# A change to a kernel

A Trainium2 kernel in raw Bass. Each change is traced through the code before it is run; then its result is given, and at the end why.

## The inputs

From the reference program:

~~~python
kernel_name = 'mk_sandwich_d2_jaxref_r8_0720e9'
~~~

The reference program's inputs, by name, type and shape:

~~~text
L0_attn_h: float32 [2, 512, 256]
L0_attn_wq: float32 [2048, 256]
L0_attn_bq: float32 [2048]
L0_attn_wk: float32 [2048, 256]
L0_attn_bk: float32 [2048]
L0_attn_wv: float32 [2048, 256]
L0_attn_bv: float32 [2048]
L0_attn_wo: float32 [256, 2048]
L0_attn_bo: float32 [256]
L0_attn_ln_g: float32 [256]
L0_attn_ln_b: float32 [256]
L0_ffn_gate_W_packed: int32 [2048, 128]
L0_ffn_gate_scales: float32 [2048, 8]
L0_ffn_up_W_packed: int32 [2048, 128]
L0_ffn_up_scales: float32 [2048, 8]
L0_ffn_down_W_packed: int32 [256, 1024]
L0_ffn_down_scales: float32 [256, 64]
L1_attn_W_qkv: float32 [768, 256]
L1_attn_W_out: float32 [256, 256]
L1_ffn_lut: float32 [16]
L1_ffn_gate_idx: int32 [688, 256]
L1_ffn_up_idx: int32 [688, 256]
L1_ffn_down_idx: int32 [256, 688]
~~~

## The kernel

This version passes the check below. Parts that the changes do not touch are left out, as marked.

~~~python
from contextlib import ExitStack
import concourse.bass as bass
from concourse import mybir
ALU = mybir.AluOpType
ACT = mybir.ActivationFunctionType
AX_X = mybir.AxisListType.X
F32 = mybir.dt.float32
F16 = mybir.dt.float16
BF16 = mybir.dt.bfloat16
FP8 = mybir.dt.float8e4
I32 = mybir.dt.int32
U16 = mybir.dt.uint16
U8 = mybir.dt.uint8
P = 128
B, S, D = 2, 512, 256
TPB = S // P
KC = D // P
HEADS, DK = 16, 128
HD = HEADS * DK
LN_EPS = 1e-5
MASKED = -1e30
X_SCALE = 16.0
W_SCALE = 256.0
P_SCALE = 64.0
UNITS = B * HEADS
TRI = TPB * (TPB + 1) // 2
W_COLS = 1024
W_PIECES = HEADS + 2
GROUP = 6
LATE_LOWS = (4, 5, 7, 8, 10, 11, 13, 14, 16, 18, 20, 21)
LOWS_AT = {**{s: (s + 3,) for s in range(-1, GROUP - 3)}, **{s: (GROUP + i,) for i, s in enumerate(LATE_LOWS)}}
FIRST, OTHER = 1, 0
RESIDUAL_STEPS = (8, 9, 10, 11, 12, 13, 14, 15)
# ... lines 34 to 39 stand in the diff
                 3: (((4, 1),), ((5, 1),)), **{s: (((GROUP + i, 0),), ((GROUP + i, 1),)) for i, s in enumerate(LATE_LOWS)}}
LOW_HALVES = tuple(p for parts in LOW_HALVES_AT.values() for part in parts for p in part)
FREED_AT = {1: (2,), 2: (3,), 3: (4,), 4: (5, 6), **{s: (GROUP + i,) for i, s in enumerate(LATE_LOWS) if i}}
DONE = GROUP + HEADS
POWER_AT = (DONE + 3, DONE + 6)
HALVED = DONE + 2
MLP = 2048
M_TILES = MLP // P
NIBBLES = 2
Q_BLOCK = 32
Q_ROWS = Q_BLOCK // NIBBLES
Q_COLS = 512
Q_PIECES = 3 * MLP // Q_COLS
UNPACK_AT = {2: 3, 4: 4, 7: 5}
SCALED_AT = {0: 4, 1: 5, 3: 6, 4: 7, 5: 8, 6: 9, 8: 10, 9: 11}
HIGH_AT = {0: 3, 1: 4, 2: 5, 4: 6, 5: 7, 6: 8, 7: 9, 9: 10, 10: 11}
ENTRIES_AT = {4: 0, 6: 2, 8: 4, 11: 6}
LATE_UNTIL = 13
FP4_AS_FP8 = 64.0
DW = 1024
FT = D // P
ATT_SCALE = 16.0
CUM_EPS = 1e-9
OUT1_SCALE = (D // 16) ** -0.5
FFN_SCALE = 1 / W_SCALE
# ... lines 65 to 69 left out
DOWN_COLS = I_TILES * D
# ... lines 71 to 80 left out
A_UNITS = 2 * B
ROWS_OF = ((0, TPB), (TPB, 2 * TPB), (TPB, TPB + 2), (TPB + 2, 2 * TPB))
RUN1, RUN2, RUN3, RUN4 = 0, M_TILES, B * M_TILES, B * M_TILES + I_TILES
# ... lines 84 to 89 left out
COPIED = ((0, 0), (0, 1), (3, 0))
# ... lines 91 to 94 left out
def sandwich(nc, x_in, per_head, small_rows, bo, ropes, w1T, packed, scales, codes, lut, out):
    with ExitStack() as ctx:
        def sb(name, shape, dt):
            return ctx.enter_context(nc.sbuf_tensor(name, shape, dt))
        def sem(name):
            return ctx.enter_context(nc.semaphore(name))
        bank = [ctx.enter_context(nc.psum_tensor(f"bank{i}", [P, 512], F32)) for i in range(8)]
        acc_bank, row_bank, proj_bank, o_bank = bank[0:2], bank[2:6], bank[6], bank[7]
        S_bank, T_bank = row_bank[0:2], row_bank[2:4]
        x = sb("x", [P, B * TPB, D], F32)
        xa = sb("xa", [P, B * TPB, D], F32)
        nrm = sb("nrm", [P, B * TPB, D], F32)
        stats = sb("stats", [P, B * TPB, 6], F32)
        mv = sb("mv", [P, B * TPB, 2], F32)
        mv0 = sb("mv0", [P, TPB, 2], F32)
        std0 = sb("std0", [P, TPB], F32)
        less_mean0 = sb("less_mean0", [P, B, TPB], F32)
        square0 = sb("square0", [P, TPB], F32)
        var0 = sb("var0", [P, 4, TPB], F32)
        rstd0 = sb("rstd0", [P, 4, TPB], F32)
        shift0 = sb("shift0", [P, 4, TPB], F32)
        eps_twice = sb("eps_twice", [P, 1], F32)
        var_eps = sb("var_eps", [P, B * TPB], F32)
        minus_half = sb("minus_half", [P, B * TPB], F32)
        rstd = sb("rstd", [P, B * TPB], F32)
        shift = sb("shift", [P, B * TPB], F32)
        eps_ln = sb("eps_ln", [P, 1], F32)
        unread = sb("unread", [P, 1], F32)
        xT = sb("xT", [P, 2, S], F32)
        stage = sb("stage", [P, 4, W_COLS], F32)
        xTh = sb("xTh", [P, KC, B * S], F16)
        xTl = sb("xTl", [P, KC, B * S], F16)
# ... lines 127 to 134 left out
        ln_g, ln_b = small[:, 0:KC], small[:, KC:2 * KC]
        bias_q, bias_k, bias_v = (small[:, 2 * KC + i * HEADS:2 * KC + (i + 1) * HEADS] for i in range(3))
        bo_row = sb("bo_row", [P, D], F32)
# ... lines 138 to 142 left out
        byte = xT[:, 0, :].bitcast(U8).rearrange("p (i n) -> p i n", n=Q_COLS)
# ... lines 144 to 162 left out
        parts = sb("parts", [P, 2 * TRI * P], F16)
# ... lines 164 to 172 left out
        row_parts = [parts[:, q * (q + 1) * P:(q + 1) * (q + 2) * P].rearrange("p (k i n) -> p k i n", i=2, n=P)
# ... lines 174 to 176 left out
        G_bank, U_bank = S_bank, T_bank
# ... lines 178 to 184 left out
        idx16 = [xT[:, c, :].bitcast(F16).rearrange("p (i n) -> p i n", n=512) for c in (1, 0)]
# ... lines 186 to 193 left out
        atth = [parts[:, i * S:(i + 1) * S] for i in range(2)]
        attl = [parts[:, (2 + i) * S:(3 + i) * S] for i in range(2)]
# ... lines 196 to 253 left out
        a_y = sem("a_y")
        a_nrm = sem("a_nrm")
        d_bn0 = sem("d_bn0")
        d_var0 = sem("d_var0")
        a_std0 = sem("a_std0")
        d_rstd0 = sem("d_rstd0")
        a_mean0 = sem("a_mean0")
        a_square0 = sem("a_square0")
        g_var0 = sem("g_var0")
        g_norm0 = sem("g_norm0")
        g_mean0 = sem("g_mean0")
        d_qkl = sem("d_qkl")
        d_nrm0 = sem("d_nrm0")
        a_nrm0 = sem("a_nrm0")
        a_xa = sem("a_xa")
        d_nrm = sem("d_nrm")
        d_y = sem("d_y")
        d_vec = sem("d_vec")
# ... lines 272 to 277 stand in the diff
        d_wl = sem("d_wl")
        t_proj = sem("t_proj")
        t_v = sem("t_v")
        t_S = sem("t_S")
        t_pv = sem("t_pv")
        t_op = sem("t_op")
        a_exp = sem("a_exp")
        a_ph = sem("a_ph")
        a_qkh = sem("a_qkh")
        a_vh = sem("a_vh")
        a_oh = sem("a_oh")
        d_max = sem("d_max")
        d_rope = sem("d_rope")
        d_pl = sem("d_pl")
        d_vl = sem("d_vl")
        a_rinv = sem("a_rinv")
        d_rinv = sem("d_rinv")
        d_ol = sem("d_ol")
# ... lines 296 to 309 left out
        def of_head(h, w, c=0):
            o = w * D + c * DK
            n = D if w == 3 else DK
# ... lines 313 to 322 left out
        def event(phase, part, what):
            return EVENTS.index((phase, part, what))
# ... lines 325 to 328 left out
        def y_halves(phase, part):
            passes = [e[:2] for e in SHIFTED if e[2] == "y"]
            return sum(len(rows_of(q)) // 2 for _, q in passes[:passes.index((phase, part))])
        def x_pass(phase, part):
            return [e[:2] for e in SHIFTED if e[2] == "x"].index((phase, part))
# ... lines 334 to 337 left out
        def half_turn(phase, u):
            return B * len(TURNS) + HALF_TURNS.index((phase, u))
# ... lines 340 to 345 left out
        def pieces_of(n):
            if RUN2 <= n < RUN3:
                unit, j = B + (n - RUN2) // RUN2_HALF, (n - RUN2) % RUN2_HALF
            elif n >= RUN4:
                unit, j = B + (n - RUN4) // RUN4_HALF, (n - RUN4) % RUN4_HALF
# ... lines 351 to 363 left out
        def scaled_half(n):
            rows = slice(OTHER * TPB + n % 2 * 2, OTHER * TPB + n % 2 * 2 + 2)
            return (nrm, xa)[n // 2][:, rows, :].rearrange("p t n -> p (t n)")
        def wait_low(engine, j, half):
            if (j, half) in POOL_HALVES:
                engine.wait_ge(g_wl, POOL_HALVES.index((j, half)) + 1)
            else:
                engine.wait_ge(d_wl, LOW_HALVES.index((j, half)) + 1)
        def there(u):
            return 0 <= u < UNITS
        def head(u):
            if u < GROUP:
                return FIRST, u, u % 2
            if u < DONE:
                return OTHER, u - GROUP, u % 2
            return FIRST, u - HEADS, u % 2
        def place(b):
            return (FIRST, OTHER).index(b)
# ... lines 382 to 384 left out
        def _(sp):
# ... lines 386 to 408 left out
            for t in (0, 2):
                row = FIRST * TPB + t
# ... lines 411 to 414 left out
            load_x(OTHER)
# ... lines 416 to 436 left out
            sp.wait_ge(d_acc, B)
# ... lines 438 to 444 left out
            for part in (0, 2, 3):
                rows = row_slice(part)
                sp.wait_ge(d_x, ADDS.index((3, part)) + 1)
# ... lines 448 to 450 left out
        def _(pool):
# ... lines 452 to 454 left out
            pool.memset(eps_ln[:, :], LN_EPS).then_inc(g_const, 1)
            pool.memset(minus_half[:, :], -0.5).then_inc(g_const, 1)
            pool.memset(zerob[:, :], 0.0).then_inc(g_const, 1)
            pool.memset(eps_twice[:, :], LN_EPS ** 2).then_inc(g_const, 1)
            pool.wait_ge(g_const, 7)
            for m in (identf, identb):
                pool.affine_select(out=m[:, :], in_=m[:, :], compare_op=ALU.not_equal, fill=1.0, base=0,
                                   pattern=[[-1, P]], channel_multiplier=1).then_inc(g_ident, 1)
            pool.affine_select(out=maskb[:, :], in_=maskb[:, :], compare_op=ALU.is_ge, fill=MASKED, base=0,
                               pattern=[[-1, P]], channel_multiplier=1).then_inc(g_ident, 1)
            pool.wait_ge(g_ident, 3)
            pool.tensor_tensor(twice[:, :], identf[:, 0:HALF], identf[:, HALF:P], ALU.add).then_inc(g_twice, 1)
            def residual(i):
                b = (FIRST, OTHER)[i // TPB]
                t = b * TPB + i % TPB
                pool.wait_ge(s_bo, 16)
                pool.wait_ge(a_xa, place(b) + 1)
                pool.wait_ge(d_part, 1)
                pool.tensor_tensor(xa[:, t, :], xa[:, t, :], bo_row[:, :], ALU.add).then_inc(g_res, 1)
            def rotate(u):
                b, h, p = head(u)
                low, high = slice(0, HALF), slice(HALF, P)
                cos_a, sin_a, cos_b, sin_b = (turned[:, p, i, :] for i in range(4))
                pool.wait_ge(d_rope, 2 * u + 2)
                if u - 2 in RESIDUAL_STEPS:
                    pool.wait_ge(g_res, RESIDUAL_STEPS.index(u - 2) + 1)
                if u > 1:
                    pool.wait_ge(g_qkl, lows_of(u, 0) - 1)
                else:
                    pool.wait_ge(d_qkl, 2)
                    pool.wait_ge(g_norm0, 3)
                for w, part in enumerate((low, high)):
                    pool.tensor_tensor(rr[low, w, :], cos_a[part], sin_b[part], ALU.subtract)
                    pool.tensor_tensor(rr[high, w, :], cos_b[part], sin_a[part], ALU.add).then_inc(g_rot, 1)
            def low_qk(u):
                b, h, p = head(u)
                pool.wait_ge(g_rot, rotations(u, 1))
                pool.wait_ge(a_qkh, 2 * u + 1)
                pool.tensor_tensor(qkl[:, p, 0, :], rr[:, 0, :], qkh[:, p, 0, :], ALU.subtract).then_inc(g_qkl, 1)
                if u - 1 in POWER_AT:
                    rstd_of(0, 0, "yx"[POWER_AT.index(u - 1)])
# ... lines 496 to 508 stand in the diff
                if n < 2:
                    pool.wait_ge(s_w[j], 16)
                    pool.tensor_scalar(scaled_half(n), stage[:, j, cols], W_SCALE, None, ALU.mult).then_inc(g_scaled, 1)
                    pool.wait_ge(g_scaled, n + 1)
                else:
                    pool.wait_ge(a_scaled, n - 1)
                pool.wait_ge(a_wh, j + 1)
                pool.tensor_tensor(w_low(j)[:, cols], scaled_half(n), w_high(j)[:, cols], ALU.subtract).then_inc(g_wl, 1)
            def norms0():
                pool.wait_ge(d_var0, 1)
                pool.tensor_scalar(less_mean0[:, FIRST, :], mv0[:, :, 0], -1.0, None, ALU.mult).then_inc(g_mean0, 1)
                pool.wait_ge(g_mean0, 1)
                norm0(2 + FIRST, FIRST, mv0[:, :, 1], 1.0, LN_EPS)
                pool.wait_ge(d_nrm0, TPB)
                half_low_w(0)
                pool.wait_ge(d_xTl, KC)
                half_low_w(1)
# ... lines 526 to 543 stand in the diff
                pool.wait_ge(d_bits, 2 * (j // 2) + 2)
                if j >= 3:
                    pool.wait_ge(d_fl, j - 2)
                for c in range(NIBBLES):
                    code = bits_of(j // 2)[:, c, j % 2, :].bitcast(FP8)
                    pool.tensor_tensor(w32[j % 3][:, c, :], code, scl[:, j % 4, :], ALU.mult).then_inc(g_w32, 1)
            def low_inter(n, rows=P):
                pool.wait_ge(a_ih, n + 1)
                pool.tensor_tensor(il[n % 2][0:rows, :], inter[0:rows, n % 2, :], ih[n % 2][0:rows, :],
                                   ALU.subtract).then_inc(g_il, 1)
            def weights_of(u):
                rows = phi[u % 2][:, 1, :]
                pool.wait_ge(d_ksum, u + 1)
                pool.wait_ge(d_phi, 2 * u + 2)
                if u:
                    pool.wait_ge(d_att, u)
                pool.tensor_tensor(den, rows, k_sum, ALU.mult).then_inc(g_den, 1)
                pool.wait_ge(d_cum, u + 1)
                pool.tensor_tensor(num, rows, kv_sum, ALU.mult).then_inc(g_num, 1)
            def rstd_of(phase, part, what):
                n, rows = event(phase, part, what), row_slice(part)
                scale = 1.0 if what == "x" or (phase, part) in COPIED else ATT1_SCALE if phase == 2 else FFN_SCALE
                pool.wait_ge(d_var, n + 1)
                pool.tensor_scalar(var_eps[:, rows], mv[:, rows, 1], LN_EPS / scale ** 2, None, ALU.add).then_inc(g_var, 1)
                pool.wait_ge(g_var, n + 1)
                pool.tensor_tensor(rstd[:, rows], var_eps[:, rows], minus_half[:, rows], ALU.pow).then_inc(g_rstd, 1)
# ... lines 570 to 636 left out
        def _(act):
            for t in (1, 3):
                row = FIRST * TPB + t
# ... lines 640 to 642 left out
            def first_std0():
                act.wait_ge(d_var0, 1)
                act.activation(std0[:, :], mv0[:, :, 1], ACT.Sqrt, bias=eps_twice[:, 0:1], scale=1.0 + LN_EPS).then_inc(a_std0, 1)
            def other_spread0():
                tiles = range(OTHER * TPB, (OTHER + 1) * TPB)
                act.wait_ge(s_x[OTHER], 16)
                for t in tiles:
                    last = act.activation(xa[:, t, :], x[:, t, :], ACT.Identity, scale=-1.0 / D,
                                          accum_out=less_mean0[:, OTHER, t % TPB:t % TPB + 1])
                last.then_inc(a_mean0, 1)
                act.wait_ge(a_mean0, 1)
                for t in tiles:
                    last = act.activation(xa[:, t, :], x[:, t, :], ACT.Square, bias=less_mean0[:, OTHER, t % TPB:t % TPB + 1],
                                          accum_out=square0[:, t % TPB:t % TPB + 1])
                last.then_inc(a_square0, 1)
            def normal_x0(b, what):
                i = 1 if what == "nrm" else 2 + b
                dst, done = (nrm, a_nrm0) if what == "nrm" else (xa, a_xa)
                if b == OTHER:
                    act.wait_ge(g_wl, 2 if what == "nrm" else 4)
                act.wait_ge(g_norm0, NORM0_ORDER.index(i) + 1)
                for t in range(TPB):
                    last = act.activation(dst[:, b * TPB + t, :], x[:, b * TPB + t, :], ACT.Identity,
                                          scale=rstd0[:, i, t:t + 1], bias=shift0[:, i, t:t + 1])
                last.then_inc(done, 1)
            def normal(part, dst, src):
                return [act.activation(dst[i], src[i], ACT.Identity, scale=rstd[:, t:t + 1], bias=shift[:, t:t + 1])
                        for i, t in enumerate(rows_of(part))]
            def sums_of(phase, part):
                if (phase, part) in COPIED:
                    return [nrm[:, t, :] for t in rows_of(part)]
                if phase == 2:
                    return [side_bank[t // 2 % 2][:, t % 2 * D:t % 2 * D + D] for t in rows_of(part)]
                return [acc_bank[t // 2 % 2][:, t % 2 * D:t % 2 * D + D] for t in rows_of(part)]
            def normal_pair(t0):
                act.wait_ge(d_shift, SHIFTED.index((0, 0, "y")) + 1)
                for t in (t0, t0 + 1):
                    last = act.activation(nrm[:, t, :], nrm[:, t, :], ACT.Identity, scale=rstd[:, t:t + 1], bias=shift[:, t:t + 1])
                last.then_inc(a_y, 1)
            def normal_y(phase, part):
                act.wait_ge(d_shift, SHIFTED.index((phase, part, "y")) + 1)
                for i, last in enumerate(normal(part, [nrm[:, t, :] for t in rows_of(part)], sums_of(phase, part))):
                    if i % 2:
                        last.then_inc(a_y, 1)
            def normal_x(phase, part):
                act.wait_ge(d_shift, SHIFTED.index((phase, part, "x")) + 1)
# ... lines 689 to 695 stand in the diff
                act.activation(w_high(j), stage[:, j % 4, :], ACT.Copy, scale=W_SCALE).then_inc(a_wh, 1)
            def table(func):
                act.activation(unread[:, :], eps_ln[:, :], func)
            table(ACT.Sqrt)
            first_std0()
            high_w(0)
            act.wait_ge(d_vec, 1)
            for c in range(KC):
                act.wait_ge(t_xT, KC)
                if c == 1:
                    act.wait_ge(d_xT, 1)
                act.activation(xTh[:, c, FIRST * S:(FIRST + 1) * S], T_bank[c][:, :], ACT.Identity,
                               scale=ln_g[:, c:c + 1], bias=ln_b[:, c:c + 1]).then_inc(a_xTh, 1)
            high_w(1)
            other_spread0()
            high_w(2)
            act.wait_ge(a_square0, 1)
            for n in (2, 3):
                j, half = POOL_HALVES[n]
                act.activation(scaled_half(n), stage[:, j, half * W_COLS // 2:(half + 1) * W_COLS // 2], ACT.Copy,
                               scale=W_SCALE).then_inc(a_scaled, 1)
            def exp(u, q):
# ... lines 718 to 720 left out
                act.activation(row, row, ACT.Exp, bias=nmax[:, p, q:q + 1],
                               accum_out=psum_row[:, p, q:q + 1]).then_inc(a_exp, 1)
            def high_p(u, q):
                b, h, p = head(u)
                if q == 0:
                    act.wait_ge(d_rinv, u + 1)
                    act.activation(rscaled[:, p, :], rinv[:, p, :], ACT.Copy, scale=P_SCALE).then_inc(a_rinv, 1)
# ... lines 728 to 730 left out
                act.activation(row_parts[q][:, :, 0, :], row_bank[q][:, 0:(q + 1) * P].rearrange("p (k n) -> p k n", n=P),
                               ACT.Copy, scale=rscaled[:, p, q:q + 1]).then_inc(a_ph, 1)
# ... lines 733 to 741 left out
            def high_v(u):
                b, h, p = head(u)
                act.wait_ge(t_v, u + 1)
                act.activation(vh[:, p, :], o_bank[:, :], ACT.Copy, scale=1 / (X_SCALE * W_SCALE)).then_inc(a_vh, 1)
            def high_o(u):
# ... lines 747 to 750 left out
                act.activation(oh[:, p, :], o_bank[:, :], ACT.Identity, bias=bias_v[:, h:h + 1]).then_inc(a_oh, 1)
            def normal_x_pair(t0):
                act.wait_ge(d_shift, SHIFTED.index((0, 0, "x")) + 1)
                for t in (t0, t0 + 1):
                    last = act.activation(nrm[:, t, :], x[:, t, :], ACT.Identity, scale=rstd[:, t:t + 1], bias=shift[:, t:t + 1])
                if t0:
                    last.then_inc(a_nrm, 1)
            def step(s):
# ... lines 759 to 780 left out
                if s == -1:
                    table(ACT.Exp)
                    normal_x0(OTHER, "nrm")
# ... lines 784 to 789 left out
                if s in X0_TURN_AT:
                    high_xT0(OTHER, (X0_TURN_AT[s],))
# ... lines 792 to 800 left out
            def spread_entry(e):
                act.wait_ge(d_lut, 3)
                act.wait_ge(g_twice, 1)
                act.activation(spread[:, e, 0:HALF], twice[:, :], ACT.Copy, scale=lut_own[:, e:e + 1])
                act.activation(spread[:, e, HALF:P], twice[:, :], ACT.Copy, scale=lut_rest[:, e:e + 1]).then_inc(a_lut, 1)
            def high_fp4(j):
                w, cols = q_piece(j)
                act.wait_ge(g_w32, NIBBLES * (j + 1))
                act.activation(fh[w][:, :, cols], w32[j % 3][:, :, :], ACT.Copy, scale=W_SCALE * FP4_AS_FP8).then_inc(a_fh, 1)
            def high_xT(phase, b, cs=range(KC)):
                for c in cs:
                    act.wait_ge(t_xT, TURNS.index((phase, b)) * KC + c + 1)
                    act.activation(xTh[:, c, b * S:(b + 1) * S], turn_bank(phase, b, c)[:, :], ACT.Copy, scale=X_SCALE).then_inc(a_xTh, 1)
            def high_half(phase, u):
                act.wait_ge(t_xT, half_turn(phase, u) + 1)
                act.activation(xTh[:, :, tokens(u)], half_bank(phase, u)[:, :].rearrange("p (c n) -> p c n", n=UNIT),
                               ACT.Copy, scale=X_SCALE).then_inc(a_xTh, 1)
# ... lines 818 to 832 left out
            def gate_of(n, func, rows=P):
# ... lines 834 to 836 left out
                act.activation(gel[0:rows, n % 2, :], G_bank[n % 2][0:rows, :], func,
                               scale=1 / (X_SCALE * W_SCALE)).then_inc(a_gelu, 1)
# ... lines 839 to 846 left out
            def exponents(u):
                for w in range(2):
# ... lines 849 to 851 left out
                    act.activation(pos[:, w, :], qkv_bank(u, w)[:, :], ACT.Relu, scale=1 / (X_SCALE * W_SCALE))
                    act.activation(expo[:, w, :], qkv_bank(u, w)[:, :], ACT.Exp, scale=1 / (X_SCALE * W_SCALE)).then_inc(a_expo, 1)
# ... lines 854 to 859 left out
            for s in STEPS:
# ... lines 861 to 863 left out
                if s in BYTES_AT:
                    to_bytes(BYTES_AT.index(s))
# ... lines 866 to 958 left out
        def _(dve):
# ... lines 960 to 975 left out
            def normalised(part, dst, src):
                for t, to, rows in zip(rows_of(part), dst, src):
                    last = dve.tensor_scalar(to, rows, mv[:, t, 0:1], rstd[:, t:t + 1], ALU.subtract, ALU.mult)
# ... lines 979 to 984 left out
            def shifted(phase, part, what):
                n, rows = event(phase, part, what), row_slice(part)
                dve.wait_ge(g_rstd, n + 1)
                dve.scalar_tensor_tensor(out=shift[:, rows], in0=mv[:, rows, 0], scalar=-1.0, in1=rstd[:, rows],
                                         op0=ALU.mult, op1=ALU.mult).then_inc(d_shift, 1)
            def row_tiles(a, part):
                return [a[:, t, :] for t in rows_of(part)]
            def first_spread0():
                for t in range(TPB):
                    dve.wait_ge(s_first[t], 16)
                    last = dve.bn_stats(stats[:, FIRST * TPB + t, :], x[:, FIRST * TPB + t, :])
                last.then_inc(d_bn0, 1)
                dve.wait_ge(d_bn0, 1)
                for t in range(TPB):
                    last = dve.bn_aggr(mv0[:, t, :], stats[:, FIRST * TPB + t, :])
                last.then_inc(d_var0, 1)
            def first_norm():
                dve.wait_ge(a_std0, 1)
                dve.reciprocal(rstd0[:, 0, :], std0[:, :]).then_inc(d_rstd0, 1)
                dve.wait_ge(d_rstd0, 1)
                for t in range(TPB):
# ... lines 1006 to 1016 stand in the diff
                    dve.tensor_tensor(xTl[:, c, b * S:(b + 1) * S], xT[:, c, :], xTh[:, c, b * S:(b + 1) * S],
                                      ALU.subtract).then_inc(d_xTl, 1)
            def half_low_w(j, half):
                cols = slice(half * W_COLS // 2, (half + 1) * W_COLS // 2)
                dve.wait_ge(a_wh, j + 1)
                dve.scalar_tensor_tensor(out=w_low(j)[:, cols], in0=stage[:, j % 4, cols], scalar=W_SCALE, in1=w_high(j)[:, cols],
                                         op0=ALU.mult, op1=ALU.subtract).then_inc(d_wl, 1)
            def prepare(s, late):
                for j, half in LOW_HALVES_AT.get(s, ((), ()))[late]:
                    half_low_w(j, half)
            first_spread0()
            first_norm()
            dve.wait_ge(s_small, 16)
            for lo, hi, scale in ((0, 2 * KC, X_SCALE), (2 * KC, 2 * KC + 2 * HEADS, X_SCALE * W_SCALE),
# ... lines 1031 to 1039 stand in the diff
            dve.wait_ge(d_vec, 3)
            def fields(pair):
                r = byte[:, 2 * (pair % 2):2 * (pair % 2) + 2, :].rearrange("p i n -> p (i n)").bitcast(I32)
                return [r] + [bits_of(pair)[:, e, :, :].rearrange("p i n -> p (i n)").bitcast(I32) for e in range(3)]
            def unpacked(pair, parts=range(3)):
                r, low, high, sign = fields(pair)
                dve.wait_ge(a_byte, 2 * pair + 2)
                if pair >= 2:
                    dve.wait_ge(g_w32, 2 * NIBBLES * (pair - 1))
                if 0 in parts:
                    dve.tensor_scalar(low, r, 2, 0x1C1C1C1C, ALU.logical_shift_left, ALU.bitwise_and)
                if 1 in parts:
                    dve.tensor_scalar(sign, r, 4, -0x7F7F7F80, ALU.logical_shift_left, ALU.bitwise_and)
                if 2 in parts:
                    dve.tensor_scalar(high, r, 2, 0x1C1C1C1C, ALU.logical_shift_right, ALU.bitwise_and).then_inc(d_bits, 1)
            def signed(pair, parts=range(2)):
                r, low, high, sign = fields(pair)
                dve.wait_ge(d_bits, 2 * pair + 1)
                if 0 in parts:
                    dve.tensor_tensor(low, low, sign, ALU.bitwise_or)
                if 1 in parts:
# ... lines 1061 to 1067 left out
            def rotate(u, w):
                b, h, p = head(u)
                bias = (bias_q, bias_k)[w][:, h:h + 1]
# ... lines 1071 to 1076 left out
                dve.scalar_tensor_tensor(out=turned[:, p, 2 * w:2 * w + 2, :], in0=both, scalar=bias, in1=rope[:, :, :],
                                         op0=ALU.add, op1=ALU.mult).then_inc(d_rope, 1)
            def rotated_first():
                cos_a, sin_a, cos_b, sin_b = (turned[:, 0, i, :] for i in range(4))
                dve.wait_ge(d_rope, 2)
                for w, part in enumerate((slice(0, HALF), slice(HALF, P))):
                    dve.tensor_tensor(rr[0:HALF, w, :], cos_a[part], sin_b[part], ALU.subtract)
                    dve.tensor_tensor(rr[HALF:P, w, :], cos_b[part], sin_a[part], ALU.add).then_inc(d_rot, 1)
                dve.wait_ge(d_rot, 2)
                for w in range(2):
                    dve.wait_ge(a_qkh, w + 1)
                    dve.tensor_tensor(qkl[:, 0, w, :], rr[:, w, :], qkh[:, 0, w, :], ALU.subtract).then_inc(d_qkl, 1)
# ... lines 1089 to 1092 left out
            def low_p(u, q):
                b, h, p = head(u)
                dve.wait_ge(a_ph, TPB * u + q + 1)
                dve.scalar_tensor_tensor(out=row_parts[q][:, :, 1, :],
                                         in0=row_bank[q][:, 0:(q + 1) * P].rearrange("p (k n) -> p k n", n=P),
                                         scalar=rscaled[:, p, q:q + 1], in1=row_parts[q][:, :, 0, :],
                                         op0=ALU.mult, op1=ALU.subtract).then_inc(d_pl, 1)
            def low_v(u):
                b, h, p = head(u)
                dve.wait_ge(a_vh, u + 1)
                dve.scalar_tensor_tensor(out=vl[:, p, :], in0=o_bank[:, :], scalar=1 / (X_SCALE * W_SCALE), in1=vh[:, p, :],
                                         op0=ALU.mult, op1=ALU.subtract).then_inc(d_vl, 1)
            def low_o(u):
                b, h, p = head(u)
                dve.wait_ge(a_oh, u + 1)
                dve.scalar_tensor_tensor(out=ol[:, p, :], in0=o_bank[:, :], scalar=bias_v[:, h:h + 1], in1=oh[:, p, :],
                                         op0=ALU.add, op1=ALU.subtract).then_inc(d_ol, 1)
            def step(s):
# ... lines 1111 to 1115 left out
                if there(s):
                    top(s, 2)
                    top(s, 3)
                if there(s):
                    prepare(s, 0)
                    beside_late(s)
                    inverse(s)
                if there(s + 2):
                    rotate(s + 2, 0)
                if there(s):
                    if s >= UNITS - 2:
                        low_v(s)
                    for q in range(TPB):
                        low_p(s, q)
                        if q == 0 and s < UNITS - 2:
                            low_v(s)
                if there(s + 2):
# ... lines 1133 to 1140 stand in the diff
                if s == GROUP + 1:
                    dve.wait_ge(t_op, GROUP)
                    dve.wait_ge(a_xa, place(FIRST) + 1)
                    for t in rows_of(FIRST):
                        last = dve.scalar_tensor_tensor(out=xa[:, t, :], in0=row_tile(acc_bank, t), scalar=1 / (P_SCALE * W_SCALE),
                                                        in1=xa[:, t, :], op0=ALU.mult, op1=ALU.add)
                    last.then_inc(d_part, 1)
                if s == DONE + 1:
                    other_sums(0)
                if s == DONE + 2:
                    dve.wait_ge(d_acc, 1)
                    tile_spread(0, nrm)
                if s == DONE + 3:
                    shifted(0, 0, "y")
                if s in (DONE + 4, DONE + 5):
                    dve.wait_ge(d_x0, s - DONE - 3)
                    tile_spread(2 * (s - DONE - 4), x)
# ... lines 1158 to 1166 left out
            def other_sums(t0):
                dve.wait_ge(t_op, DONE)
                dve.wait_ge(g_res, B * TPB)
                for t in (t0, t0 + 1):
                    last = dve.scalar_tensor_tensor(out=nrm[:, t, :], in0=row_tile(acc_bank, t), scalar=1 / (P_SCALE * W_SCALE),
                                                    in1=xa[:, t, :], op0=ALU.mult, op1=ALU.add)
                if t0:
                    last.then_inc(d_acc, 1)
            def beside_late(s):
# ... lines 1176 to 1180 left out
                if s in (DONE + 4, DONE + 5):
                    t = 2 * (s - DONE - 4)
                    dve.wait_ge(a_y, t // 2 + 1)
                    dve.tensor_tensor(x[:, t:t + 2, :], x[:, t:t + 2, :], nrm[:, t:t + 2, :], ALU.add).then_inc(d_x0, 1)
# ... lines 1185 to 1190 left out
            def row_tile(banks, t):
                return banks[t // 2 % 2][:, t % 2 * D:t % 2 * D + D]
            def block_out(phase, part):
                if (phase, part) in COPIED:
                    return row_tiles(nrm, part)
                return [row_tile(side_bank if phase == 2 else acc_bank, t) for t in rows_of(part)]
            def take_sums(phase, part, scale):
                for t in rows_of(part):
                    if phase:
                        last = dve.tensor_scalar(nrm[:, t, :], row_tile(acc_bank, t), scale, None, ALU.mult)
                    else:
                        last = dve.scalar_tensor_tensor(out=nrm[:, t, :], in0=row_tile(acc_bank, t), scalar=scale,
                                                        in1=xa[:, t, :], op0=ALU.mult, op1=ALU.add)
                last.then_inc(d_acc, 1)
                dve.wait_ge(d_acc, SUMS.index((phase, part)) + 1)
            def joined(phase, part):
                rows = row_slice(part)
                dve.tensor_tensor(x[:, rows, :], x[:, rows, :], nrm[:, rows, :], ALU.add).then_inc(d_x, 1)
            def add(phase, part):
# ... lines 1210 to 1213 left out
                else:
                    normalised(part, row_tiles(nrm, part), block_out(phase, part)).then_inc(d_acc, 1)
                    dve.wait_ge(d_acc, SUMS.index((phase, part)) + 1)
# ... lines 1217 to 1220 left out
            def spread_of_x(phase, part):
                dve.wait_ge(d_x, ADDS.index((phase, part)) + 1)
# ... lines 1223 to 1226 left out
            def attention_sums():
                dve.wait_ge(t_op, UNITS)
                dve.wait_ge(g_res, B * TPB)
                take_sums(0, FIRST, 1 / (P_SCALE * W_SCALE))
            def low_fp4(j):
                w, cols = q_piece(j)
                dve.wait_ge(a_fh, j + 1)
                dve.scalar_tensor_tensor(out=fl[w][:, :, cols], in0=w32[j % 3][:, :, :], scalar=W_SCALE * FP4_AS_FP8,
                                         in1=fh[w][:, :, cols], op0=ALU.mult, op1=ALU.subtract).then_inc(d_fl, 1)
            def low_xT(phase, b, cs=range(KC)):
                for c in cs:
                    dve.wait_ge(a_xTh, TURNS.index((phase, b)) * KC + c + 1)
                    dve.scalar_tensor_tensor(out=xTl[:, c, b * S:(b + 1) * S], in0=turn_bank(phase, b, c)[:, :], scalar=X_SCALE,
                                             in1=xTh[:, c, b * S:(b + 1) * S],
                                             op0=ALU.mult, op1=ALU.subtract).then_inc(d_xTl, 1)
            def low_half(phase, u):
                dve.wait_ge(a_xTh, half_turn(phase, u) + 1)
                dve.scalar_tensor_tensor(out=xTl[:, :, tokens(u)],
                                         in0=half_bank(phase, u)[:, :].rearrange("p (c n) -> p c n", n=UNIT), scalar=X_SCALE,
                                         in1=xTh[:, :, tokens(u)], op0=ALU.mult, op1=ALU.subtract).then_inc(d_xTl, 1)
            def lut_halves():
                dve.wait_ge(s_lut, 16)
                dve.wait_ge(g_twice, 1)
                for h in range(2):
                    rows = slice(h * HALF, (h + 1) * HALF)
                    last = dve.tensor_scalar(lut_own[rows, :], lut_row[rows, h:LUT:2], W_SCALE, None, ALU.mult)
# ... lines 1253 to 1268 left out
            def product_of(n, rows=P):
# ... lines 1270 to 1273 left out
                dve.scalar_tensor_tensor(out=inter[0:rows, n % 2, :], in0=U_bank[n % 2][0:rows, :],
                                         scalar=1 / (X_SCALE * W_SCALE), in1=gel[0:rows, n % 2, :],
                                         op0=ALU.mult, op1=ALU.mult).then_inc(d_inter, 1)
            def feature(u, w):
# ... lines 1278 to 1280 left out
                dve.scalar_tensor_tensor(out=phi[u % 2][:, w, :], in0=expo[:, w, :], scalar=1.0, in1=pos[:, w, :],
                                         op0=ALU.min, op1=ALU.add).then_inc(d_phi, 1)
            def weighted(u):
                dve.wait_ge(t_qkv, 3 * u + 3)
                dve.wait_ge(d_phi, 2 * u + 1)
                dve.scalar_tensor_tensor(out=kv, in0=qkv_bank(u, 2)[:, :], scalar=ATT_SCALE / (X_SCALE * W_SCALE),
                                         in1=phi[u % 2][:, 0, :], op0=ALU.mult, op1=ALU.mult).then_inc(d_kv, 1)
                dve.wait_ge(d_kv, u + 1)
            def running_sums(u):
                keys = phi[u % 2][:, 0, :]
                if u % 2:
                    dve.wait_ge(d_ksum, u)
                    dve.tensor_tensor(keys[:, firsts], keys[:, firsts], k_sum[:, lasts], ALU.add).then_inc(d_carry, 1)
                    dve.wait_ge(d_cum, u)
                    dve.tensor_tensor(kv[:, firsts], kv[:, firsts], kv_sum[:, lasts], ALU.add).then_inc(d_carry, 1)
# ... lines 1296 to 1298 left out
                dve.tensor_tensor_scan(k_sum, ones, keys, 0.0, ALU.mult, ALU.add).then_inc(d_ksum, 1)
                if u:
                    dve.wait_ge(g_num, u)
                dve.tensor_tensor_scan(kv_sum, ones, kv, 0.0, ALU.mult, ALU.add).then_inc(d_cum, 1)
            def inverted(u):
                dve.wait_ge(g_den, u + 1)
                dve.tensor_scalar(den, den, CUM_EPS, None, ALU.add).then_inc(d_den, 1)
                dve.wait_ge(d_den, 2 * u + 1)
                dve.reciprocal(den, den).then_inc(d_den, 1)
            def attend(u):
# ... lines 1309 to 1312 left out
                dve.tensor_tensor(att, num, den, ALU.mult).then_inc(d_att, 1)
# ... lines 1314 to 1425 left out
            for m in range(I_TILES):
# ... lines 1427 to 1429 left out
                if m == 0:
                    dve.wait_ge(t_down, RUN3)
                    spread_of(1, 3, "y", block_out(1, 3))
                    add(1, 3)
# ... lines 1434 to 1452 left out
            for m in range(I_TILES):
                product_of(RUN4 + m)
                if m == 0:
# ... lines 1456 to 1459 left out
                    add(2, 3)
# ... lines 1461 to 1467 left out
                if m == 4:
                    add(3, 0)
                    dve.wait_ge(t_down, RUN4 + RUN4_HALF)
                    spread_of(3, 2, "y", block_out(3, 2))
                if m == 5:
                    add(3, 2)
            dve.wait_ge(t_down, RUN4 + I_TILES)
            spread_of(3, 3, "y", block_out(3, 3))
            add(3, 3)
        @block.tensor
        def _(pe):
# ... lines 1479 to 1484 left out
            def turn_norm0(b, cs=range(KC)):
                pe.wait_ge(a_nrm0, 1)
                for c in cs:
                    for t in range(TPB):
                        last = pe.transpose(acc_bank[c][:, t * P:(t + 1) * P], nrm[:, b * TPB + t, c * P:(c + 1) * P], identf[:, :])
                    last.then_inc(t_xT, 1)
            def turn_first():
                for t in range(TPB):
                    pe.wait_ge(d_nrm0, t + 1)
                    for c in range(KC):
                        last = pe.transpose(T_bank[c][:, t * P:(t + 1) * P], nrm[:, FIRST * TPB + t, c * P:(c + 1) * P], identf[:, :])
                        if t == TPB - 1:
                            last.then_inc(t_xT, 1)
# ... lines 1498 to 1504 left out
            def scores(u, q):
                b, h, p = head(u)
                if q == 0:
                    pe.wait_ge(a_qkh, 2 * u + 2)
                    if u == 0:
                        pe.wait_ge(d_qkl, 2)
# ... lines 1511 to 1552 left out
                    pe.wait_ge(d_ol, u - 1)
                for t in range(TPB):
                    for c in range(KC):
                        xs = [a[:, c, b * S + t * P:b * S + (t + 1) * P] for a in (xTh, xTl)]
                        ws = of_head(h, 2, c)
                        last = product(o_bank[:, t * P:(t + 1) * P], xs, ws, c == 0, c == KC - 1)
                last.then_inc(t_v, 1)
            def weigh(u):
                b, h, p = head(u)
                pe.wait_ge(d_vl, min(u + 2, UNITS))
                for q in range(TPB):
                    pe.wait_ge(s_pT[q], 16 * (u + 1))
                for k in range(TPB):
                    vs = [a[:, p, k * P:(k + 1) * P] for a in (vh, vl)]
                    ps = [pT[:, p, k, i, k * P:S] for i in range(2)]
                    last = product(o_bank[:, k * P:S], vs, ps, k == 0, k == TPB - 1)
                last.then_inc(t_pv, 1)
            def out_project(u):
# ... lines 1571 to 1577 stand in the diff
                    opens = u in (0, GROUP, DONE) and t % 2 == 0
                    last = product(acc_bank[t // 2][:, t % 2 * D:t % 2 * D + D], os_, ws, opens, False, skip=True)
                last.then_inc(t_op, 1)
            def step(s):
                if there(s):
                    for q in range(TPB):
                        scores(s, q)
                if there(s + 2):
                    project(s + 2, 0)
                if there(s):
                    project_v(s)
                if s == 0:
                    turn_norm0(OTHER)
                if s == GROUP + 2:
                    pe.wait_ge(d_part, 1)
                if s == DONE + 2:
                    pe.wait_ge(d_acc, 1)
                if s == UNITS - 2:
                    pe.wait_ge(d_rope, 2 * UNITS)
                    turn_norm(1, 0, even_odd, (0,))
                if s == UNITS - 1:
                    pe.wait_ge(d_xTl, TURNS.index((1, 0)) * KC + 1)
# ... lines 1600 to 1604 left out
                if s == UNITS:
                    pe.wait_ge(d_pl, TPB * UNITS)
                    pe.wait_ge(d_xTl, (TURNS.index((1, 0)) + 1) * KC)
# ... lines 1608 to 1614 left out
            def turn_norm(phase, b, cols, cs=range(KC)):
                pe.wait_ge(a_nrm, x_pass(phase - 1, b) + 1)
                for c in cs:
                    for t in range(TPB):
                        last = pe.transpose(turn_bank(phase, b, c)[:, t * P:(t + 1) * P], nrm[:, b * TPB + t, cols(c)], identf[:, :])
                    last.then_inc(t_xT, 1)
            def turn_half(phase, u):
                if u == 3:
                    pe.wait_ge(d_nrm, phase - 1)
                else:
                    pe.wait_ge(a_nrm, x_pass(phase - 1, u if u >= B else 0) + 1)
# ... lines 1626 to 1629 left out
                last.then_inc(t_xT, 1)
# ... lines 1631 to 1634 left out
            def even_odd(c):
                return slice(c, D, NIBBLES)
# ... lines 1637 to 1656 left out
            def out_project1(u):
                pe.wait_ge(g_attl, u + 1)
                for t in range(2):
                    for f in range(FT):
                        o = f * UNIT + t * P
                        ws = [a[:, f, 3 * D:4 * D] for a in (w1h, w1l)]
                        last = product(out_bank(u)[:, t * D:(t + 1) * D], [a[u % 2][:, o:o + P] for a in (atth, attl)], ws,
# ... lines 1664 to 1682 left out
            def down(n, weights, rows):
# ... lines 1684 to 1686 left out
                for i, m in enumerate(tiles):
                    ws = weights(2, m, 0)
                    for j, t in enumerate(row_tiles):
                        o = i * width + j * P
                        hs = [a[n % 2][0:rows(m), o:o + P] for a in (ih, il)]
                        last = product(acc_bank[t // 2 % 2][:, t % 2 * D:t % 2 * D + D], hs, ws, opens_sum(n, i, t), False, skip=True)
                last.then_inc(t_down, 1)
            def last_down(n, weights):
                tiles, _, row_tiles = pieces_of(n)
                for hidden, terms, ready in ((ih, (0, 1), a_ih), (il, (0,), g_il)):
                    pe.wait_ge(ready, n + 1)
                    for i, m in enumerate(tiles):
                        ws = weights(2, m, 0)
                        for j, t in enumerate(row_tiles):
                            o = i * UNIT + j * P
                            for term in terms:
                                last = pe.matmul(acc_bank[t // 2 % 2][:, t % 2 * D:t % 2 * D + D], hidden[n % 2][0:i_rows(m), o:o + P],
                                                 ws[term], start=False, stop=False, skip_group_check=True)
                last.then_inc(t_down, 1)
            def fp4_weights(b):
                def weights(w, m, c):
# ... lines 1708 to 1711 left out
                    return [f[2][:, m % NIBBLES, m // NIBBLES * D:(m // NIBBLES + 1) * D] for f in (fh, fl)]
                return weights
            def table_weights(b):
                def weights(w, m, c):
# ... lines 1716 to 1720 left out
                    return [a[0:i_rows(m), m * D:(m + 1) * D] for a in (w2dh, w2dl)]
                return weights
            def beside_first(k):
                if k == 25:
                    turn_norm(1, 1, even_odd)
                if k in (29, 31):
                    pe.wait_ge(d_xTl, B * len(TURNS))
# ... lines 1728 to 1809 left out
            for m in range(M_TILES):
                if m:
                    gate_up(RUN1 + m, fp4_weights(0), whole, beside_first, 2 * m)
                if m == 2:
                    pe.wait_ge(d_acc, SUMS.index((0, 1)) + 1)
# ... lines 1815 to 1828 left out
            for m in range(I_TILES):
                gate_up(RUN3 + m, table_weights(0), i_rows, beside_third, 2 * m)
                if m == 1:
                    pe.wait_ge(a_y, y_halves(1, 2) + 1)
                    pe.wait_ge(d_acc, SUMS.index((1, 3)) + 1)
                down(RUN3 + m - 1, table_weights(0) if m else fp4_weights(1), i_rows if m else whole)
            turned_half(3, 2)
            for m in range(I_TILES):
# ... lines 1837 to 1839 left out
                if m == 1:
                    pe.wait_ge(d_acc, SUMS.index((3, 0)) + 1)
                down(RUN4 + m - 1, table_weights(m > 0), i_rows)
            last_down(RUN4 + I_TILES - 1, table_weights(1))
def kernel(**inputs):
# ... lines 1845 to 1851 left out
    scale = np.where(np.arange(DK)[:, None] < DK // 2, 1.0 / np.sqrt(DK), 1.0) / (X_SCALE * W_SCALE)
    ropes = np.stack([np.cos(angle) * scale, np.sin(angle) * scale]).astype(np.float32)
# ... lines 1854 to 1857 left out
    def of_heads(w):
        return w.T.reshape(KC, P, HEADS, DK).transpose(2, 1, 0, 3).reshape(HEADS, P, D)
    per_head = np.concatenate([of_heads(w) for w in (w_first, w_second, a["L0_attn_wv"])]
                              + [a["L0_attn_wo"].T.reshape(HEADS, P, D)], axis=2)
# ... lines 1862 to 1868 left out
    down = np.concatenate([a["L1_ffn_down_idx"].T, np.zeros((I_TILES * P - INTER, D), a["L1_ffn_down_idx"].dtype)])
# ... lines 1870 to 1887 left out
    args.append(nc.dram_tensor("out", (B, S, D), F32, kind="ExternalOutput").ap())
    sandwich(nc, *args)
    return run_bass_kernel_spmd(nc, [arrays], core_ids=[0]).results[0]["out"]
~~~

## The check

Each version is built for the chip and then run in the instruction-level simulator with its race detector on. The run must end, and the outputs must be finite and agree with the reference within bounds. A version can fail by a data race, a semaphore race, a deadlock, NaN or inf, wrong values, a read of memory that it has not written, or a refusal by the build. The simulator fills memory that was never written with NaN and refuses most reads of bytes that still belong to an earlier tile. The race detector takes semaphore waits and drains, with what follows from them, as order. Queue order serves between TensorE's matmuls and transposes, except in the row-tile case below; on another engine it does not order a compute instruction's write after an earlier compute instruction's read, whatever the distance. It also counts as data races, when nothing orders them, two engines on one PSUM bank and 32-partition quadrant, reads included; two matmuls from different row tiles of one tiling mode into one bank and quadrant; and two Pool instructions in which different Q7 cores both read or both write the same 16 partitions, the cores being counted from each operand's start partition. A wait on an engine's compute instruction covers its earlier compute instructions. Most reads of SBUF or PSUM bytes last written under another tensor's name are refused, padding included.

## Change 1, to the kernel above

~~~diff
--- before.py
+++ after.py
@@ -34,6 +34,7 @@
 X0_NORM_AT = {6: (FIRST, "xa"), 11: (OTHER, "xa")}
 BYTES_AT = (23, 24, 25, 27)
 X0_TURN_AT = {0: 0, 1: 1}
+LATE_NORM_AT = (5, 6, 7)
 NORM0_ORDER = (2 + FIRST, 1, 2 + OTHER)
 POOL_HALVES = ((0, 0), (1, 0), (2, 0), (0, 1))
 LOW_HALVES_AT = {0: (((1, 1),), ((3, 0),)), 1: (((2, 1),), ((4, 0),)), 2: (((3, 1),), ((5, 0),)),
@@ -272,6 +273,7 @@
         g_res = sem("g_res")
         t_xT = sem("t_xT")
         d_xT = sem("d_xT")
+        a_xT = sem("a_xT")
         a_xTh = sem("a_xTh")
         d_xTl = sem("d_xTl")
         a_wh = sem("a_wh")
@@ -496,13 +498,16 @@
                 pool.wait_ge(a_qkh, 2 * u + 2)
                 for cols in (slice(0, S // 2), slice(S // 2, S)) if u >= HALVED else (slice(0, S),):
                     pool.tensor_tensor(qkl[:, p, 1, cols], rr[:, 1, cols], qkh[:, p, 1, cols], ALU.subtract).then_inc(g_qkl, 1)
-            def norm0(i, b, var, scale, eps):
+            def norm0(i, b, var, scale, eps, parts=range(3)):
                 n = 2 * NORM0_ORDER.index(i)
-                pool.tensor_scalar(var0[:, i, :], var, scale, eps, ALU.mult, ALU.add).then_inc(g_var0, 1)
-                pool.wait_ge(g_var0, n + 1)
-                pool.tensor_tensor(rstd0[:, i, :], var0[:, i, :], minus_half[:, 0:TPB], ALU.pow).then_inc(g_var0, 1)
-                pool.wait_ge(g_var0, n + 2)
-                pool.tensor_tensor(shift0[:, i, :], less_mean0[:, b, :], rstd0[:, i, :], ALU.mult).then_inc(g_norm0, 1)
+                if 0 in parts:
+                    pool.tensor_scalar(var0[:, i, :], var, scale, eps, ALU.mult, ALU.add).then_inc(g_var0, 1)
+                if 1 in parts:
+                    pool.wait_ge(g_var0, n + 1)
+                    pool.tensor_tensor(rstd0[:, i, :], var0[:, i, :], minus_half[:, 0:TPB], ALU.pow).then_inc(g_var0, 1)
+                if 2 in parts:
+                    pool.wait_ge(g_var0, n + 2)
+                    pool.tensor_tensor(shift0[:, i, :], less_mean0[:, b, :], rstd0[:, i, :], ALU.mult).then_inc(g_norm0, 1)
             def half_low_w(n):
                 j, half = POOL_HALVES[n]
                 cols = slice(half * W_COLS // 2, (half + 1) * W_COLS // 2)
@@ -526,18 +531,18 @@
                 pool.wait_ge(a_mean0, 1)
                 pool.wait_ge(a_square0, 1)
                 norm0(1, OTHER, square0[:, :], (1.0 + LN_EPS) / D, LN_EPS ** 2)
-                norm0(2 + OTHER, OTHER, square0[:, :], 1.0 / D, LN_EPS)
             def step(s):
                 if s == -1:
                     norms0()
                 if s == 0:
-                    pool.wait_ge(d_qkl, 2)
                     half_low_w(2)
                     half_low_w(3)
                     pool.wait_ge(g_wl, 4)
                 if there(s + 1) and s >= 0:
                     rotate(s + 1)
                     low_qk(s + 1)
+                if s in LATE_NORM_AT:
+                    norm0(2 + OTHER, OTHER, square0[:, :], 1.0 / D, LN_EPS, (LATE_NORM_AT.index(s),))
                 if s in RESIDUAL_STEPS:
                     residual(RESIDUAL_STEPS.index(s))
             def scaled(j):
@@ -689,7 +694,10 @@
                 normal(part, [nrm[:, t, :] for t in rows_of(part)], [x[:, t, :] for t in rows_of(part)])[-1].then_inc(a_nrm, 1)
             def high_xT0(b, cs=range(KC)):
                 for c in cs:
-                    act.wait_ge(d_xT, place(b) * KC + c + 1)
+                    act.wait_ge(t_xT, place(b) * KC + c + 1)
+                    act.activation(xT[:, c, :], acc_bank[c][:, :], ACT.Identity,
+                                   scale=ln_g[:, c:c + 1], bias=ln_b[:, c:c + 1]).then_inc(a_xT, 1)
+                    act.wait_ge(a_xT, c + 1)
                     act.activation(xTh[:, c, b * S:(b + 1) * S], xT[:, c, :], ACT.Copy).then_inc(a_xTh, 1)
             def high_w(j):
                 act.wait_ge(s_w[j % 4], 16 * (j // 4 + 1))
@@ -1006,11 +1014,10 @@
                     row = FIRST * TPB + t
                     dve.tensor_scalar(nrm[:, row, :], x[:, row, :], mv0[:, t, 0:1], rstd0[:, 0, t:t + 1],
                                       ALU.subtract, ALU.mult).then_inc(d_nrm0, 1)
-            def turned_x0(b, cs=range(KC)):
-                for c in cs:
-                    dve.wait_ge(t_xT, place(b) * KC + c + 1)
-                    dve.tensor_scalar(xT[:, c, :], (acc_bank if b == OTHER else T_bank)[c][:, :], ln_g[:, c:c + 1], ln_b[:, c:c + 1],
-                                      ALU.mult, ALU.add).then_inc(d_xT, 1)
+            def turned_x0(c):
+                dve.wait_ge(t_xT, c + 1)
+                dve.tensor_scalar(xT[:, c, :], T_bank[c][:, :], ln_g[:, c:c + 1], ln_b[:, c:c + 1],
+                                  ALU.mult, ALU.add).then_inc(d_xT, 1)
             def low_xT0(b, cs=range(KC)):
                 for c in cs:
                     dve.wait_ge(a_xTh, place(b) * KC + c + 1)
@@ -1031,9 +1038,9 @@
                                   (2 * KC + 2 * HEADS, 2 * KC + 3 * HEADS, P_SCALE)):
                 dve.tensor_scalar(small[:, lo:hi], small[:, lo:hi], scale, None, ALU.mult).then_inc(d_vec, 1)
             dve.wait_ge(d_vec, 1)
-            turned_x0(FIRST, (1,))
+            turned_x0(1)
             dve.wait_ge(a_xTh, 1)
-            turned_x0(FIRST, (0,))
+            turned_x0(0)
             dve.wait_ge(d_xT, 2)
             low_xT0(FIRST)
             dve.wait_ge(s_rope, 16)
@@ -1133,8 +1140,6 @@
                     rotate(s + 2, 1)
                 if s == -2:
                     rotated_first()
-                if s in X0_TURN_AT:
-                    turned_x0(OTHER, (X0_TURN_AT[s],))
                 if s - 1 in X0_TURN_AT:
                     low_xT0(OTHER, (X0_TURN_AT[s - 1],))
                 prepare(s, 1)
@@ -1571,7 +1576,7 @@
                 b, h, p = head(u)
                 pe.wait_ge(d_ol, u + 1)
                 if u == 0:
-                    pe.wait_ge(d_xT, B * KC)
+                    pe.wait_ge(a_xT, KC)
                 for t in range(TPB):
                     os_ = [a[:, p, t * P:(t + 1) * P] for a in (oh, ol)]
                     ws = of_head(h, 3)
~~~

### Trace

1. The hunks in order.
- Constants: adds `LATE_NORM_AT = (5, 6, 7)`, a map of Pool steps.
- Semaphores: adds `a_xT`.
- Pool `norm0`: gains `parts`. It touches `var0`, `rstd0`, `shift0`, `g_var0` and `g_norm0`.
- Pool `norms0` and `step`: the third `norm0` call leaves `norms0` and is issued in thirds at steps 5, 6 and 7. Step 0 loses `pool.wait_ge(d_qkl, 2)`.
- ACT `high_xT0`: now reads `acc_bank[c]`, writes `xT[:, c, :]`, raises `a_xT`, then writes `xTh`.
- DVE `turned_x0`: keeps only the FIRST form, from `T_bank`.
- DVE preamble: calls renamed.
- DVE `step`: the OTHER `turned_x0` calls are removed.
- PE `out_project`: at u = 0 waits `a_xT >= KC` in place of `d_xT >= B * KC`.

2. ACT's new affine: `act.activation(xT[:, c, :], acc_bank[c][:, :], ACT.Identity, scale=ln_g[:, c:c + 1], bias=ln_b[:, c:c + 1])`. ScalarE reads PSUM and writes SBUF, and `[P, 1]` scale and bias are legal. The same form already stands in ACT's FIRST turn from `T_bank`. `ln_g` and `ln_b` are scaled by DVE, and ACT has waited `d_vec >= 1` before its own FIRST turn. The operands are legal and written.

3. Who fills `acc_bank[c]`? PE's `turn_norm0(OTHER)` at its step 0, with `last.then_inc(t_xT, 1)` per c. FIRST gave counts 1 and 2, so OTHER gives 3 and 4. ACT waits `place(OTHER) * KC + c + 1`, which is 3 for c = 0 and 4 for c = 1. These match.

4. Could ACT overwrite `xT` while DVE's `low_xT0(FIRST)` still reads it? PE's `scores(0, 0)` has `pe.wait_ge(d_qkl, 2)`, and `d_qkl` comes from `rotated_first`, which DVE issues after `low_xT0(FIRST)`. A wait on an engine's compute instruction covers its earlier compute instructions. PE transposes later than `scores`, and ACT waits on that transpose through `t_xT`. The write comes after the reads.

5. ACT's second activation reads `xT` after `act.wait_ge(a_xT, c + 1)`. For c = 0 the value is 1, for c = 1 it is 2, with only these two increments printed. DVE's `low_xT0(OTHER, (c,))` waits `a_xTh >= place(OTHER) * KC + c + 1`, raised by that second activation, so it follows both ACT instructions.

6. `out_project(0)` waits `a_xT >= 2` before PE writes `acc_bank`. ACT's read of both banks is complete by then. `d_xT` now ends at 2 where it ended at 4; the printed waits on it are `act.wait_ge(d_xT, 1)` and `dve.wait_ge(d_xT, 2)`, both still met. Any wait in omitted lines cannot be judged.

7. Removal of `pool.wait_ge(d_qkl, 2)` at Pool step 0. `half_low_w(2)` and `half_low_w(3)` now start sooner. They wait `a_scaled >= n - 1` and `a_wh >= j + 1`, then write `w_low(j)`. Where `w_low` lies is in omitted lines, so no overlap with DVE's early work can be shown. `rotate(1)` still contains its own `pool.wait_ge(d_qkl, 2)`, which protects `rr`.

8. The moved `norm0`. After the change `norms0` raises `g_norm0` as follows: `norm0(2 + FIRST, ...)` makes it 1, and `norm0(1, OTHER, ...)` makes it 2. The third increment comes from part 2 of the split call. At Pool step 5 part 0 raises `g_var0` to 5. Step 6 has n = 4, waits `g_var0 >= 5`, and raises it to 6. Step 7 waits `g_var0 >= 6` and raises `g_norm0` to 3. Within the split, the counts agree.

9. Which waits on `g_norm0` need 3? ACT's `normal_x0` waits `NORM0_ORDER.index(i) + 1`: for FIRST "xa" that is 1, for OTHER "nrm" that is 2, and for OTHER "xa" that is 3. The last is at step 11 through `X0_NORM_AT`, later than Pool step 7, so ACT alone would be served.

10. Pool itself has another such wait. In `rotate(u)`: `if u > 1: pool.wait_ge(g_qkl, lows_of(u, 0) - 1)`, `else: pool.wait_ge(d_qkl, 2)` and `pool.wait_ge(g_norm0, 3)`. No hunk touches this. Is it reached with u of at most 1 before step 7? Pool's `step(s)` has `if there(s + 1) and s >= 0: rotate(s + 1)`. At s = 0, `there(1)` holds, so `rotate(1)` is issued and takes the `else` branch.

11. The Pool run by hand.
- Step -1: `norms0`, leaving `g_norm0` = 2.
- Step 0: `half_low_w(2)`, `half_low_w(3)`, `g_wl >= 4`, then `rotate(1)`, which waits `d_rope >= 4`, `d_qkl >= 2` and `g_norm0 >= 3`. The value is 2.
- The increment to 3 belongs to Pool's own step 7, queued behind this wait on the same engine.

Could another call raise it? The only printed increment of `g_norm0` is in `norm0`, and the printed calls of `norm0` are those three. `NORM0_ORDER` has three entries, and before the change the three calls in `norms0` reached 3 before step 0. Pool's queue is in order, so the wait can never be met.

12. What follows from the stall: `g_rot` and `g_qkl` for unit 1 never rise, so unit 1's low query and key parts are never written and the other engines stop in turn.

13. Weighing. The ACT move of the turn closes on `t_xT`, `a_xT` and `a_xTh`. The dropped `d_qkl` wait leaves an unseen placement open, only a possible race. The Pool wait in step 10 blocks on every schedule, before any result is stored. The forecast is a hang: Pool waits at `rotate(1)` for its own later increment.

Verdict before the run: it deadlocks (chance of passing: 3 in 100).

### Result

The version deadlocked.

~~~text
DeadlockException: Deadlock detected!
simulate(): machine quiescent with 26 timeline(s) still parked — deadlock:
  core 0 I-1251: parked on SemWait { wait: SyncWait { sync_type: semaphore, id: 219, ant_name: Some("g_rot"), wait_mode: sem_ge_imm, wait_value: Some(1), wait_reg: None }, receive_overhead_ns: 8 }
  core 0 I-2882: parked on SemWait { wait: SyncWait { sync_type: semaphore, id: 204, ant_name: Some("a_ph"), wait_mode: sem_ge_imm, wait_value: Some(1), wait_reg: None }, receive_overhead_ns: 7 }
[cut]
~~~

## Trying a fix

Steps 10 and 11 found it: `rotate(1)` waits `g_norm0 >= 3` at 2, so `g_rot >= 1` stays parked; `a_ph >= 1` likely follows. The cut message omits `g_norm0`. `rotate(1)` needs 2; the late thirds need waits before `rotate(7)`, `rotate(8)` and `rotate(9)`, like `g_res`.

~~~diff
--- before.py
+++ after.py
@@ -479,4 +479,7 @@
                 cos_a, sin_a, cos_b, sin_b = (turned[:, p, i, :] for i in range(4))
                 pool.wait_ge(d_rope, 2 * u + 2)
+                if u - 2 in LATE_NORM_AT:
+                    done, count = ((g_var0, 5), (g_var0, 6), (g_norm0, 3))[LATE_NORM_AT.index(u - 2)]
+                    pool.wait_ge(done, count)
                 if u - 2 in RESIDUAL_STEPS:
                     pool.wait_ge(g_res, RESIDUAL_STEPS.index(u - 2) + 1)
@@ -485,5 +488,5 @@
                 else:
                     pool.wait_ge(d_qkl, 2)
-                    pool.wait_ge(g_norm0, 3)
+                    pool.wait_ge(g_norm0, 2)
                 for w, part in enumerate((low, high)):
                     pool.tensor_tensor(rr[low, w, :], cos_a[part], sin_b[part], ALU.subtract)
~~~

Before `rotate(1)` two `norm0` calls raise `g_norm0` to 2, so that wait is met. The late thirds reach `g_var0` 5, `g_var0` 6 and `g_norm0` 3 at steps 5, 6 and 7, each ahead of the rotation that waits for it, and keep crossed Q7 cores apart. The remaining risk is the dropped `d_qkl` wait, or a left-out wait on `d_xT`; neither shows a conflict in print. Chance of passing: 85 in 100.

The patched version passed the check.

The pass confirms that `rotate(1)` can go on at 2, so the deadlock is cured; the patched version was not run on a chip. The try says that `rotate(1)` needs 2, but `pool.wait_ge(g_wl, 4)` at step 0 waits for a later Pool instruction and so already covers both `norm0` calls of `norms0`; the wait for 2 adds no order there. The waits before `rotate(7)`, `rotate(8)` and `rotate(9)` follow from the crossed partition halves in `rotate` and the check's rule on Q7 cores, but no run tested them alone. The split of `norm0` and the dropped `d_qkl` wait at step 0 are kept.

## Why change 1 failed

An in-order queue decides the case: a wait cannot be met by an increment queued behind it on the same engine. Before the change, `norms0` held every `norm0` call ahead of step 0. A chip should hang too: the Trainium skill gives each engine its own instruction stream ("Trainium Architecture — The Big Picture") and names unsatisfiable semaphore waits among the usual causes of a hang ("Debugging Trainium Hangs").

The trace in hindsight. The forecast was right, and by the right cause. Steps 10 and 11 decided it, and they hold.

Step 7 rested on left-out lines, the placement of `w_low`, and left open whether dropping `pool.wait_ge(d_qkl, 2)` races. The patched version does not restore that wait at step 0 and passed, so the simulator reported no race there; that settles nothing about a chip. The same pass covers the ACT turn closed in steps 2 to 6. Step 6's unseen waits on `d_xT` met no failure in that pass.

Step 8 recounted the late thirds but did not ask what orders them before the next `rotate`. The patched version answers that with waits on `g_var0` and `g_norm0`.

To carry over. When an increment is moved later on an engine's own queue, list every wait on that semaphore on the same engine, unchanged lines included, and recount the value reached before each one. A wait on another engine belongs in the list too, since the moved increment may itself depend on what that engine does after its wait.
